# A change to a kernel

A Trainium2 kernel in Tile for eight cores. Each change is traced through the code before it is run; then its result is given, and at the end why.

## The inputs

From the reference program:

~~~python
kernel_name = 'mk_flamingo_gated_d1_seqx_r8_8afc83'
~~~

The reference program's inputs, by name, type and shape, before any split over the cores:

~~~text
x: bfloat16 [32, 56, 128]
ctx_1024: bfloat16 [32, 1500, 128]
g_xattn: bfloat16 [1]
g_ffn: bfloat16 [1]
L0_xattn_Wq: bfloat16 [128, 128]
L0_xattn_bq: bfloat16 [128]
L0_xattn_Wk: bfloat16 [128, 128]
L0_xattn_bk: bfloat16 [128]
L0_xattn_Wv: bfloat16 [128, 128]
L0_xattn_bv: bfloat16 [128]
L0_xattn_Wo: bfloat16 [128, 128]
L0_xattn_bo: bfloat16 [128]
L0_ffn_router_w: bfloat16 [160, 128]
L0_ffn_expert_bias: bfloat16 [160]
L0_ffn_w_gate: bfloat16 [160, 64, 128]
L0_ffn_w_down: bfloat16 [160, 128, 64]
L0_ffn_w_gate_shared: bfloat16 [64, 128]
L0_ffn_w_down_shared: bfloat16 [128, 64]
~~~

## The kernel

This version passes the check below.

~~~python
import numpy as np
import ml_dtypes
import concourse.tile as tile
from concourse import mybir, bass
BF = mybir.dt.bfloat16
F32 = mybir.dt.float32
AF = mybir.ActivationFunctionType
ALU = mybir.AluOpType
NB, T, C, D, H = 4, 56, 1500, 128, 16
KC, CW = 12, 125
HT = 112
NA, NBT = 168, 56
GROUPS = ((112, 0), (56, 112), (56, 168))
NE, NI = 160, 64
NJ = 80
def input_shard_spec():
    c = ("core_a", "core_b", "hbm")
    return {"x": (c, None, None), "ctx_1024": (c, None, None)}
def _consts():
    cb = np.zeros((128, 128 + 2 * T), np.float32)
    cb[:, :128] = np.eye(128)
    for s in range(2):
        for r in range(128):
            if s == 0 or r >= 32:
                cb[r, 128 + s * T + (s * 96 + r) % T] = 1.0
    cf = np.zeros((128, 8 + 64), np.float32)
    for p in range(128):
        cf[p, (p % 64) // 8] = 1.0 / np.sqrt(8.0)
        for s in range(2):
            h = (s * 96 + p) // T
            cf[p, 8 + s * 32 + h * 8:8 + s * 32 + h * 8 + 8] = 1.0
    return cb.astype(ml_dtypes.bfloat16), cf
def kernel(tc, ins, outs):
    nc = tc.nc
    cbn, cfn = _consts()
    cb_d = nc.inline_tensor(cbn, name="cst_bf")
    cf_d = nc.inline_tensor(cfn, name="cst_f32")
    with tc.sbuf_pool(name="sb", bufs=1) as sb, \
            tc.sbuf_pool(name="wk", bufs=2) as wk, \
            tc.tile_pool(name="dr", bufs=1, space=bass.MemoryType.DRAM) as dr, \
            tc.psum_pool(name="ps", bufs=3) as ps, \
            tc.psum_pool(name="ps1", bufs=1) as ps1:
        cst = sb.tile([128, 128 + 2 * T], BF, name="cst")
        cstf = sb.tile([128, 72], F32, name="cstf")
        ident = cst[:, 0:128]
        xs = sb.tile([HT, 2, D], BF, name="xs")
        xq = sb.tile([T, 2, D], BF, name="xq")
        wkT = sb.tile([128, 128], BF, name="wkT")
        wkn = sb.tile([128, 128], BF, name="wkn")
        kT = sb.tile([128, C + 3], BF, name="kT")
        QT = sb.tile([128, NB, H * T], BF, name="QT")
        wqT = sb.tile([128, 128], BF, name="wqT")
        wvT = sb.tile([128, 128], BF, name="wvT")
        woT = sb.tile([128, 128], BF, name="woT")
        ctxT = sb.tile([128, NB * C + 16], BF, name="ctxT")
        bqc = sb.tile([128, 1], BF, name="bqc")
        bvc = sb.tile([128, 1], BF, name="bvc")
        mhalf = sb.tile([128, 1], F32, name="mhalf")
        nc.vector.memset(mhalf[:], -0.5)
        zz = sb.tile([128, 512], BF, name="zz")
        nc.vector.memset(zz[:], 0.0)
        warm = sb.tile([128, 1], F32, name="warm")
        nc.scalar.activation(warm[:], mhalf[:], AF.Exp)
        nc.scalar.dma_start(out=xs[:], in_=ins["x"].rearrange("b t d -> (b t) d").rearrange("(h p) d -> p h d", p=HT))
        nc.gpsimd.dma_start(out=cst[:], in_=cb_d[:, :])
        cf = ins["ctx_1024"].rearrange("b c d -> (b c) d")
        rwT = sb.tile([128, NE], BF, name="rwT")
        wgsT = sb.tile([128, NI], BF, name="wgsT")
        wdsn = sb.tile([128, NI], BF, name="wdsn")
        wdsT = sb.tile([NI, 128], BF, name="wdsT")
        wgT = sb.tile([128, NE * NI], BF, name="wgT")
        wdn = sb.tile([128, NE, NI], BF, name="wdn")
        wdT = sb.tile([128, NJ, 128], BF, name="wdT")
        wg = ins["L0_ffn_w_gate"].rearrange("e i h -> (e i) h")
        wd = ins["L0_ffn_w_down"].rearrange("e h i -> h e i")
        def load_ctx(a, b):
            nc.sync.dma_start_transpose(out=ctxT[:, a:b], in_=cf[a:b, :])
        def load_wd(j):
            nc.sync.dma_start(out=wdn[:, j * 40:(j + 1) * 40, :], in_=wd[:, j * 40:(j + 1) * 40, :])
        load_ctx(0, 512)
        nc.sync.dma_start_transpose(out=wkT[:], in_=ins["L0_xattn_Wk"][:, :])
        nc.sync.dma_start_transpose(out=wqT[:], in_=ins["L0_xattn_Wq"][:, :])
        nc.gpsimd.dma_start(out=cstf[:], in_=cf_d[:, :])
        nc.gpsimd.dma_start(out=bqc[:], in_=ins["L0_xattn_bq"].rearrange("(p o) -> p o", o=1))
        load_ctx(512, 1504)
        nc.sync.dma_start_transpose(out=wvT[:], in_=ins["L0_xattn_Wv"][:, :])
        load_ctx(1504, 3008)
        load_wd(0)
        load_ctx(3008, 4512)
        load_wd(1)
        load_ctx(4512, 6000)
        load_wd(2)
        nc.sync.dma_start_transpose(out=woT[:], in_=ins["L0_xattn_Wo"][:, :])
        nc.sync.dma_start_transpose(out=rwT[:], in_=ins["L0_ffn_router_w"][:, :])
        nc.sync.dma_start_transpose(out=wgsT[:], in_=ins["L0_ffn_w_gate_shared"][:, :])
        nc.sync.dma_start(out=wdsn[:], in_=ins["L0_ffn_w_down_shared"][:, :])
        load_wd(3)
        for j in range(4):
            nc.sync.dma_start_transpose(out=wgT[:, j * 2560:(j + 1) * 2560], in_=wg[j * 2560:(j + 1) * 2560, :])
        for j in range(4):
            nc.sync.dma_start_transpose(out=wdT[:, j * 20:(j + 1) * 20, :],
                                        in_=wdn[:, j * 40:(j + 1) * 40, :].rearrange("h e i -> h (e i)"))
        V = sb.tile([CW, NB * KC, 4, 33], BF, name="V")
        nc.vector.memset(V[:, :, :, 32:33], 1.0)
        tg = sb.tile([128, 2], F32, name="tg")
        last = {}
        def layernorm(src, dst, n=HT):
            st = wk.tile([HT, 6], F32, name="st")
            mv = wk.tile([HT, 2], F32, name="mv")
            rs = wk.tile([HT, 1], F32, name="rs")
            nc.vector.bn_stats(out=st[0:n], in_=src)
            nc.vector.bn_aggr(out=mv[0:n], in_=st[0:n])
            nc.vector.tensor_scalar(rs[0:n], mv[0:n, 1:2], 1e-5, None, ALU.add)
            last["pow"] = nc.gpsimd.tensor_tensor(rs[0:n], rs[0:n], mhalf[0:n, :], ALU.pow)
            nc.vector.tensor_scalar(dst, src, mv[0:n, 0:1], rs[0:n], ALU.subtract, ALU.mult)
        xn1 = sb.tile([HT, 2, D], BF, name="xn1")
        xnT1 = sb.tile([128, 2, HT], BF, name="xnT1")
        qm = sb.tile([128, NB, 8 * T], BF, name="qm")
        def qt_norm(h):
            layernorm(xs[:, h, :], xn1[:, h, :])
        def qt_trans(h):
            p = ps1.tile([128, HT], BF, name="mt", tag="m")
            nc.tensor.transpose(p[:], xn1[:, h, :], ident[0:HT, 0:HT])
            nc.vector.tensor_copy(xnT1[:, h, :], p[:])
        def qt_proj(h):
            pq = ps1.tile([128, HT], F32, name="pq", tag="m")
            nc.tensor.matmul(pq[:], lhsT=wqT[:], rhs=xnT1[:, h, :], start=True, stop=True)
            for i in range(2):
                nc.vector.scalar_tensor_tensor(
                    qm[:, 2 * h + i, :].rearrange("p (j t) -> p j t", j=8),
                    pq[:, i * T:(i + 1) * T].unsqueeze(1).to_broadcast([128, 8, T]), bqc[:],
                    cstf[:, 0:8].unsqueeze(2).to_broadcast([128, 8, T]), ALU.add, ALU.mult)
        qt_norm(0)
        qt_norm(1)
        nc.gpsimd.dma_start(out=wkn[:], in_=ins["L0_xattn_Wk"][:, :])
        nc.gpsimd.dma_start(out=xq[:], in_=ins["x"].rearrange("b t d -> t b d")[:, 2:4, :])
        nc.gpsimd.dma_start(out=bvc[:], in_=ins["L0_xattn_bv"].rearrange("(p o) -> p o", o=1))
        rows = sb.tile([1, 128 + NE], BF, name="rows")
        nc.gpsimd.dma_start(out=rows[:, 0:128], in_=ins["L0_xattn_bo"].rearrange("(o p) -> o p", o=1))
        nc.gpsimd.dma_start(out=rows[:, 128:128 + NE], in_=ins["L0_ffn_expert_bias"].rearrange("(o p) -> o p", o=1))
        gg = sb.tile([128, 2], BF, name="gg")
        nc.gpsimd.dma_start(out=gg[:, 0:1], in_=ins["g_xattn"][:].partition_broadcast(128))
        nc.gpsimd.dma_start(out=gg[:, 1:2], in_=ins["g_ffn"][:].partition_broadcast(128))
        ones = sb.tile([1, 128], BF, name="ones")
        nc.gpsimd.memset(ones[:], 1.0)
        nc.gpsimd.memset(ctxT[:, NB * C:], 0.0)
        def make_k(n):
            lo, hi = (500 * n + 3 if n else 0), 500 * n + 503
            w = hi - lo
            if n:
                p = ps1.tile([128, 512], F32, name="pk", tag="m")
                nc.tensor.matmul(p[:, 0:w], lhsT=wkT[:], rhs=ctxT[:, lo:hi], start=True, stop=True)
                nc.vector.tensor_copy(kT[:, lo:hi], p[:, 0:w])
            else:
                p = ps.tile([128, 2, 512], F32, name="S", tag="S")
                nc.tensor.matmul(p[:, 0, 0:w], lhsT=wkT[:], rhs=ctxT[:, lo:hi], start=True, stop=True)
                nc.scalar.copy(kT[:, 0:256], p[:, 0, 0:256])
                nc.scalar.copy(kT[:, 256:w], p[:, 0, 256:w])
        def make_v(b, g):
            p = ps1.tile([128, 4, 128], F32, name="pv", tag="m")
            for i in range(4):
                c0 = b * C + (g * 4 + i) * CW
                nc.tensor.matmul(p[:, i, :], lhsT=ctxT[:, c0:c0 + 128], rhs=wvT[:], start=(i == 0), stop=True,
                                 skip_group_check=True)
            k0 = b * KC + g * 4
            nc.vector.tensor_copy(V[:, k0:k0 + 4, :, 0:32],
                                  p[0:CW, :, :].rearrange("p k (g j) -> p k g j", g=4))
        Ss, Es, Os = {}, {}, {}
        def make_q(b):
            p = ps.tile([128, 2, 512], F32, name="S", tag="S")
            for a in range(2):
                r = slice(64 * a, 64 * a + 64)
                nc.tensor.matmul(p[:, a, 0:448], lhsT=wkn[r, :], rhs=qm[r, b, :], start=True, stop=True)
            nc.vector.tensor_copy(QT[:, b, :].rearrange("p (a c) -> p a c", a=2), p[:, :, 0:448])
        def score(b, k):
            p = ps.tile([128, 2, 512], F32, name="S", tag="S")
            c0 = b * C + k * CW
            for a in range(2):
                if b == 0:
                    r = slice(64 * a, 64 * a + 64)
                    nc.tensor.matmul(p[:, a, 0:448], lhsT=kT[r, c0:c0 + 128], rhs=qm[r, 0, :], start=True, stop=True)
                else:
                    nc.tensor.matmul(p[:, a, 0:448], lhsT=ctxT[:, c0:c0 + 128],
                                     rhs=QT[:, b, a * 448:(a + 1) * 448], start=True, stop=True)
            Ss[b, k] = p
        def expo(b, k):
            e = wk.tile([128, H * T], BF, name="E", bufs=4)
            p = Ss.pop((b, k))
            nc.scalar.activation(e[0:CW, :].rearrange("p (a c) -> p a c", a=2), p[0:CW, :, 0:448], AF.Exp)
            Es[b, k] = e
        def av(b, k):
            if k == 0:
                Os[b] = ps1.tile([128, 8, 33], F32, name="O", tag="O")
            o, e = Os[b], Es.pop((b, k))
            for g in range(4):
                for s in range(2):
                    c0 = g * 224 + s * 96
                    nc.tensor.matmul(o[:, g * 2 + s, :], lhsT=e[0:CW, c0:c0 + 128], rhs=V[:, b * KC + k, g, :],
                                     start=(k == 0 and g == 0 and s == 0), stop=(k == KC - 1), skip_group_check=True)
        aT = sb.tile([128, NB * T], BF, name="aT")
        den = sb.tile([128, NB, 8], F32, name="den")
        oms = {}
        def finish(b):
            o = Os.pop(b)
            om = wk.tile([128, 2, 4, 32], BF, name="om")
            tmp = wk.tile([128, 4, 2, 32], F32, name="tmp")
            rec = wk.tile([128, 8], F32, name="rec")
            nc.vector.tensor_copy(den[:, b, :], o[:, :, 32])
            nc.vector.reciprocal(rec[:], den[:, b, :])
            o4 = o[:].rearrange("p (g s) j -> p g s j", s=2)
            msk = cstf[:, 8:72].rearrange("p (s j) -> p s j", s=2).unsqueeze(1).to_broadcast([128, 4, 2, 32])
            nc.vector.tensor_tensor(tmp[:], o4[:, :, :, 0:32], msk, ALU.mult)
            nc.vector.tensor_tensor(om[:].rearrange("p s g j -> p g s j"), tmp[:],
                                    rec[:].rearrange("p (g s) -> p g s", s=2).unsqueeze(3).to_broadcast([128, 4, 2, 32]),
                                    ALU.mult)
            oms[b] = om
        def finish2(b):
            om = oms.pop(b)
            pa = ps1.tile([128, T], F32, name="pa", tag="m")
            for s in range(2):
                nc.tensor.matmul(pa[:], lhsT=om[:, s, :, :].rearrange("p g j -> p (g j)"),
                                 rhs=cst[:, 128 + s * T:128 + (s + 1) * T], start=(s == 0), stop=(s == 1))
            nc.vector.tensor_scalar(aT[:, b * T:(b + 1) * T], pa[:], bvc[:], None, ALU.add)
        x2 = sb.tile([HT, 3, D], F32, name="x2")
        xT2 = sb.tile([128, 2, NB * T], BF, name="xT2")
        cbt = [sb.tile([128, NJ, n], BF, name=f"cbt{g}") for g, (n, _) in enumerate(GROUPS)]
        def boundary(g):
            n, t0 = GROUPS[g]
            xin = xs[:, 0, :] if g == 0 else xq[:, g - 1, :]
            py = ps1.tile([HT, 128], F32, name="py", tag="m")
            nc.tensor.matmul(py[0:n, :], lhsT=aT[:, t0:t0 + n], rhs=woT[:], start=True, stop=False)
            nc.tensor.matmul(py[0:n, :], lhsT=ones[:, 0:n], rhs=rows[:, 0:128], start=False, stop=True)
            nc.vector.scalar_tensor_tensor(x2[0:n, g, :], py[0:n, :], tg[0:n, 0:1], xin, ALU.mult, ALU.add)
            xn = wk.tile([HT, D], F32, name="xn")
            hl = wk.tile([HT, 2, D], BF, name="hl")
            layernorm(x2[0:n, g, :], xn[0:n, :], n)
            nc.vector.tensor_copy(hl[0:n, 0, :], xn[0:n, :])
            nc.vector.tensor_tensor(hl[0:n, 1, :], xn[0:n, :], hl[0:n, 0, :], ALU.subtract)
            yield
            pt = ps1.tile([128, 2, HT], BF, name="pt", tag="m")
            for i in range(2):
                nc.tensor.transpose(pt[:, i, 0:n], hl[0:n, i, :], ident[0:n, 0:n])
            nc.vector.tensor_copy(xT2[:, :, t0:t0 + n], pt[:, :, 0:n])
            yield
            pr = ps1.tile([HT, NE], F32, name="pr", tag="m")
            nc.tensor.matmul(pr[0:n, :], lhsT=xT2[:, 0, t0:t0 + n], rhs=rwT[:], start=True, stop=False)
            nc.tensor.matmul(pr[0:n, :], lhsT=xT2[:, 1, t0:t0 + n], rhs=rwT[:], start=False, stop=False)
            nc.tensor.matmul(pr[0:n, :], lhsT=ones[:, 0:n], rhs=rows[:, 128:128 + NE], start=False, stop=True)
            yield
            pb = wk.tile([HT, NE], F32, name="pb")
            nc.scalar.activation(pb[0:n], pr[0:n, :], AF.Tanh, scale=0.5)
            nc.vector.tensor_scalar(pb[0:n], pb[0:n], 1.0, 0.5, ALU.add, ALU.mult)
            m8 = wk.tile([HT, 8], F32, name="m8")
            nc.vector.max(out=m8[0:n], in_=pb[0:n])
            rest = wk.tile([HT, NE], F32, name="rest")
            nc.vector.match_replace(out=rest[0:n], in_to_replace=m8[0:n], in_values=pb[0:n], imm_value=0.0)
            sm = wk.tile([HT, 1], F32, name="sm")
            nc.vector.reduce_sum(out=sm[0:n], in_=m8[0:n], axis=mybir.AxisListType.X)
            nc.vector.tensor_scalar(sm[0:n], sm[0:n], 1e-9, None, ALU.add)
            rw = wk.tile([HT, 1], F32, name="rw")
            nc.vector.reciprocal(rw[0:n], sm[0:n])
            nc.vector.tensor_tensor(rest[0:n], pb[0:n], rest[0:n], ALU.subtract)
            cm = wk.tile([HT, NE], BF, name="cm")
            nc.vector.tensor_scalar(cm[0:n], rest[0:n], rw[0:n], 2.5, ALU.mult, ALU.mult)
            yield
            pc = ps1.tile([128, 2, HT], BF, name="pc", tag="m")
            nc.tensor.transpose(pc[:, 0, 0:n], cm[0:n, 0:128], ident[0:n, 0:n])
            nc.tensor.transpose(pc[0:32, 1, 0:n], cm[0:n, 128:160], ident[0:n, 0:n])
            ct = wk.tile([128, 2, HT], BF, name="ct")
            nc.vector.tensor_copy(ct[:, 0, 0:n], pc[:, 0, 0:n])
            nc.vector.tensor_copy(ct[0:32, 1, 0:n], pc[0:32, 1, 0:n])
            cd = dr.tile([2, NJ, n], BF, name=f"cd{g}")
            cde = cd[:].rearrange("a j t -> j a t")
            nc.sync.dma_start(out=cde[0:64], in_=ct[:, 0, 0:n])
            nc.sync.dma_start(out=cde[64:80], in_=ct[0:32, 1, 0:n])
            for q in range(2):
                for e in range(2):
                    nc.sync.dma_start(out=cbt[g][64 * e:64 * e + 64, q * 40:(q + 1) * 40, :],
                                                  in_=cd[:][e, q * 40:(q + 1) * 40, :].partition_broadcast(64))
            yield
        h1 = [sb.tile([128, NJ * NA], BF, name="h1a"), sb.tile([128, NJ * NBT], BF, name="h1b")]
        hs = sb.tile([NI, NB * T], BF, name="hs")
        xo = sb.tile([HT, 3, D], BF, name="xo")
        PARTS = ((NA, 0, 3), (NBT, 168, 8))
        units_of = [[(u, min(u + 2 * cpb, NJ)) for u in range(0, NJ, 2 * cpb)] for _, _, cpb in PARTS]
        Gs = {}
        def gate(h, u):
            n, t0, cpb = PARTS[h]
            ja, jb = units_of[h][u]
            p = ps.tile([128, 2, 512], F32, name="S", tag="S")
            for j in range(ja, jb):
                i = j - ja
                nc.tensor.matmul(p[:, i // cpb, (i % cpb) * n:(i % cpb + 1) * n], lhsT=wgT[:, j * 128:(j + 1) * 128],
                                 rhs=xT2[:, 0, t0:t0 + n], start=(i % cpb == 0), stop=True, skip_group_check=True)
            Gs[h, u] = p
        def gate_act(h, u):
            n, t0, cpb = PARTS[h]
            ja, jb = units_of[h][u]
            p = Gs.pop((h, u))
            hv = h1[h][:, ja * n:jb * n]
            if jb - ja > cpb:
                nc.scalar.activation(hv.rearrange("p (a c) -> p a c", a=2), p[:, :, 0:cpb * n], AF.Silu)
            else:
                nc.scalar.activation(hv, p[:, 0, 0:(jb - ja) * n], AF.Silu)
            if h == 0:
                hv3 = hv.rearrange("p (j t) -> p j t", t=n)
                nc.vector.tensor_tensor(hv3[:, :, 0:112], hv3[:, :, 0:112], cbt[0][:, ja:jb, :], ALU.mult)
                nc.vector.tensor_tensor(hv3[:, :, 112:168], hv3[:, :, 112:168], cbt[1][:, ja:jb, :], ALU.mult)
            else:
                nc.vector.tensor_tensor(hv, hv, cbt[2][:, ja:jb, :].rearrange("p j t -> p (j t)"), ALU.mult)
        def gate_shared(h):
            n, t0, _ = PARTS[h]
            p = ps1.tile([NI, NA], F32, name="psh", tag="m")
            nc.tensor.matmul(p[:, 0:n], lhsT=wgsT[:], rhs=xT2[:, 0, t0:t0 + n], start=True, stop=True)
            nc.scalar.activation(hs[:, t0:t0 + n], p[:, 0:n], AF.Silu)
        Ys = {}
        def down(h, u):
            n, t0, _ = PARTS[h]
            if u == 0:
                Ys[h] = ps1.tile([128, NA], F32, name="Y", tag="O")
                nc.tensor.matmul(Ys[h][:, 0:n], lhsT=wdsT[:], rhs=hs[:, t0:t0 + n], start=True, stop=False)
            for j in range(*units_of[h][u]):
                nc.tensor.matmul(Ys[h][:, 0:n], lhsT=wdT[:, j, :], rhs=h1[h][:, j * n:(j + 1) * n],
                                 start=False, stop=(j == NJ - 1))
        yT = sb.tile([128, NB * T], BF, name="yT")
        every = [sb.tile([n, 8, D], BF, name=f"every{g}") for g, (n, _) in enumerate(GROUPS)]
        ob = outs[0].rearrange("(r b) t d -> b t r d", r=8)
        def final(h):
            n, t0, _ = PARTS[h]
            if h == 0:
                tc.hold_ready_signals([list(range(8))], last["pow"].ins)
            nc.vector.tensor_scalar(yT[:, t0:t0 + n], Ys[h][:, 0:n], tg[:, 1:2], None, ALU.mult)
            for g in ((0, 1), (2,))[h]:
                m, c0 = GROUPS[g]
                pf = ps1.tile([HT, D], F32, name="pf", tag="m")
                nc.tensor.matmul(pf[0:m, :], lhsT=yT[:, c0:c0 + m], rhs=ident, start=True, stop=True)
                nc.vector.tensor_tensor(xo[0:m, g, :], pf[0:m, :], x2[0:m, g, :], ALU.add)
                with tc.collective(replica_groups=[list(range(8))], shared_outs=[every[g][:]], sems=1) as cc:
                    (recv,) = cc.sems
                    cc.remote_dma_broadcast_einops(every[g][:], xo[0:m, g, :], remote_sem=recv,
                                                   repeat="R p f -> S p R f")
                    cc.wait_inc(recv, 16, acquire=[every[g][:]])
                if g == 0:
                    for b in range(2):
                        nc.sync.dma_start(out=ob[b], in_=every[0][b * T:(b + 1) * T])
                else:
                    nc.sync.dma_start(out=ob[g + 1], in_=every[g][:])
        ET = mybir.EngineType
        units = [(b, k) for b in range(NB) for k in range(KC)]
        NU = len(units)
        def tr_wds():
            pw = ps1.tile([NI, 128], BF, name="pw", tag="m")
            nc.tensor.transpose(pw[:], wdsn[:], ident)
            nc.vector.tensor_copy(wdsT[:], pw[:])
        def tanh_g():
            nc.scalar.activation(tg[:], gg[:], AF.Tanh)
        jobs = {}
        def at(u, f, *a):
            jobs.setdefault(u, []).append(lambda: f(*a))
        at(0, make_k, 1)
        at(1, make_v, 0, 0)
        at(3, make_k, 2)
        at(4, make_v, 0, 1)
        at(4, tanh_g)
        at(5, qt_trans, 1)
        at(6, make_v, 0, 2)
        at(7, make_q, 1)
        at(8, make_v, 1, 0)
        at(10, qt_proj, 1)
        at(12, make_v, 1, 1)
        at(14, make_v, 1, 2)
        at(15, finish2, 0)
        at(16, tr_wds)
        at(18, make_q, 2)
        at(19, make_v, 2, 0)
        at(21, make_v, 2, 1)
        at(23, make_v, 2, 2)
        at(27, finish2, 1)
        at(31, make_q, 3)
        bg = [boundary(g) for g in range(3)]
        step = lambda g: next(bg[g])
        for u in (28, 32, 34, 36, 39):
            at(u, step, 0)
        at(30, make_v, 3, 0)
        at(33, make_v, 3, 1)
        at(37, make_v, 3, 2)
        at(40, finish2, 2)
        for u in (41, 43, 44, 45, 47):
            at(u, step, 1)
        for u, f in ((50, finish2), ):
            at(u, f, 3)
        for u in (51, 53, 54, 55, 57):
            at(u, step, 2)
        ffn = [(h, u) for h in range(2) for u in range(len(units_of[h]))]
        NF = len(ffn)
        def dummy(n, cols):
            p = ps1.tile([128, 512], F32, name="wu", tag="O")
            for _ in range(n):
                nc.tensor.matmul(p[:, 0:cols], lhsT=zz[:, 0:128], rhs=zz[:, 0:cols], start=True, stop=True)
        with tc.manual_schedule(engines={ET.PE, ET.Activation}):
            dummy(7, 512)
            make_k(0)
            dummy(2, 512)
            qt_trans(0)
            dummy(1, 256)
            qt_proj(0)
            dummy(2, 384)
            score(*units[0])
            score(*units[1])
            for u in range(NU):
                expo(*units[u])
                if u + 2 < NU:
                    score(*units[u + 2])
                else:
                    gate(*ffn[u + 2 - NU])
                if u >= 2:
                    av(*units[u - 2])
                    if units[u - 2][1] == KC - 1:
                        finish(units[u - 2][0])
                for f in jobs.get(u, ()):
                    f()
            gate_shared(0)
            av(*units[NU - 2])
            av(*units[NU - 1])
            finish(NB - 1)
            gate(*ffn[2])
            for i in range(NF):
                gate_act(*ffn[i])
                for f in jobs.get(NU + i, ()):
                    f()
                if i + 3 < NF:
                    gate(*ffn[i + 3])
                if ffn[i] == (1, 0):
                    gate_shared(1)
                if i > 1:
                    down(*ffn[i - 2])
                    if ffn[i - 1][0] == 1 and ffn[i - 2][0] == 0:
                        final(0)
            down(*ffn[NF - 2])
            down(*ffn[NF - 1])
            final(1)
~~~

## The check

Each version is built for the chip and then run in the instruction-level simulator with its race detector on. The run must end, and the outputs must be finite and agree with the reference within bounds. A version can fail by a data race, a semaphore race, a deadlock, NaN or inf, wrong values, a read of memory that it has not written, or a refusal by the build. The simulator fills memory that was never written with NaN and refuses most reads of bytes that still belong to an earlier tile. Tile gives a tile its slot at its first write; tiles of one tag take their slots in the order in which the code first writes them, while other ready work may be reordered; a deadlock over slots is found when the kernel is built. The race detector takes semaphore waits and drains, with what follows from them, as order. Queue order serves between TensorE's matmuls and transposes, except in the row-tile case below; on another engine it does not order a compute instruction's write after an earlier compute instruction's read, whatever the distance. It also counts as data races, when nothing orders them, two engines on one PSUM bank and 32-partition quadrant, reads included; two matmuls from different row tiles of one tiling mode into one bank and quadrant; and two Pool instructions in which different Q7 cores both read or both write the same 16 partitions, the cores being counted from each operand's start partition. A wait on an engine's compute instruction covers its earlier compute instructions. Most reads of SBUF or PSUM bytes last written under another tensor's name are refused, padding included.

## Change 1, to the kernel above

~~~diff
--- before.py
+++ after.py
@@ -313,38 +313,42 @@
             p = ps1.tile([NI, NA], F32, name="psh", tag="m")
             nc.tensor.matmul(p[:, 0:n], lhsT=wgsT[:], rhs=xT2[:, 0, t0:t0 + n], start=True, stop=True)
             nc.scalar.activation(hs[:, t0:t0 + n], p[:, 0:n], AF.Silu)
-        Ys = {}
-        def down(h, u):
+        Ys = []
+        def down_shared(h):
             n, t0, _ = PARTS[h]
-            if u == 0:
-                Ys[h] = ps1.tile([128, NA], F32, name="Y", tag="O")
-                nc.tensor.matmul(Ys[h][:, 0:n], lhsT=wdsT[:], rhs=hs[:, t0:t0 + n], start=True, stop=False)
+            if h == 0:
+                Ys.append(ps1.tile([128, NB * T], F32, name="Y", tag="O"))
+            nc.tensor.matmul(Ys[0][:, t0:t0 + n], lhsT=wdsT[:], rhs=hs[:, t0:t0 + n], start=(h == 0), stop=False,
+                             skip_group_check=True)
+        def down(g, u):
+            m, c0 = GROUPS[g]
+            h = g // 2
+            n, t0, _ = PARTS[h]
             for j in range(*units_of[h][u]):
-                nc.tensor.matmul(Ys[h][:, 0:n], lhsT=wdT[:, j, :], rhs=h1[h][:, j * n:(j + 1) * n],
-                                 start=False, stop=(j == NJ - 1))
+                o = j * n + c0 - t0
+                nc.tensor.matmul(Ys[0][:, c0:c0 + m], lhsT=wdT[:, j, :], rhs=h1[h][:, o:o + m],
+                                 start=False, stop=(j == NJ - 1), skip_group_check=True)
         yT = sb.tile([128, NB * T], BF, name="yT")
         every = [sb.tile([n, 8, D], BF, name=f"every{g}") for g, (n, _) in enumerate(GROUPS)]
         ob = outs[0].rearrange("(r b) t d -> b t r d", r=8)
-        def final(h):
-            n, t0, _ = PARTS[h]
-            if h == 0:
+        def final(g):
+            m, c0 = GROUPS[g]
+            if g == 0:
                 tc.hold_ready_signals([list(range(8))], last["pow"].ins)
-            nc.vector.tensor_scalar(yT[:, t0:t0 + n], Ys[h][:, 0:n], tg[:, 1:2], None, ALU.mult)
-            for g in ((0, 1), (2,))[h]:
-                m, c0 = GROUPS[g]
-                pf = ps1.tile([HT, D], F32, name="pf", tag="m")
-                nc.tensor.matmul(pf[0:m, :], lhsT=yT[:, c0:c0 + m], rhs=ident, start=True, stop=True)
-                nc.vector.tensor_tensor(xo[0:m, g, :], pf[0:m, :], x2[0:m, g, :], ALU.add)
-                with tc.collective(replica_groups=[list(range(8))], shared_outs=[every[g][:]], sems=1) as cc:
-                    (recv,) = cc.sems
-                    cc.remote_dma_broadcast_einops(every[g][:], xo[0:m, g, :], remote_sem=recv,
-                                                   repeat="R p f -> S p R f")
-                    cc.wait_inc(recv, 16, acquire=[every[g][:]])
-                if g == 0:
-                    for b in range(2):
-                        nc.sync.dma_start(out=ob[b], in_=every[0][b * T:(b + 1) * T])
-                else:
-                    nc.sync.dma_start(out=ob[g + 1], in_=every[g][:])
+            nc.vector.tensor_scalar(yT[:, c0:c0 + m], Ys[0][:, c0:c0 + m], tg[:, 1:2], None, ALU.mult)
+            pf = ps1.tile([HT, D], F32, name="pf", tag="m")
+            nc.tensor.matmul(pf[0:m, :], lhsT=yT[:, c0:c0 + m], rhs=ident, start=True, stop=True)
+            nc.vector.tensor_tensor(xo[0:m, g, :], pf[0:m, :], x2[0:m, g, :], ALU.add)
+            with tc.collective(replica_groups=[list(range(8))], shared_outs=[every[g][:]], sems=1) as cc:
+                (recv,) = cc.sems
+                cc.remote_dma_broadcast_einops(every[g][:], xo[0:m, g, :], remote_sem=recv,
+                                               repeat="R p f -> S p R f")
+                cc.wait_inc(recv, 16, acquire=[every[g][:]])
+            if g == 0:
+                for b in range(2):
+                    nc.sync.dma_start(out=ob[b], in_=every[0][b * T:(b + 1) * T])
+            else:
+                nc.sync.dma_start(out=ob[g + 1], in_=every[g][:])
         ET = mybir.EngineType
         units = [(b, k) for b in range(NB) for k in range(KC)]
         NU = len(units)
@@ -357,39 +361,38 @@
         jobs = {}
         def at(u, f, *a):
             jobs.setdefault(u, []).append(lambda: f(*a))
-        at(0, make_k, 1)
-        at(1, make_v, 0, 0)
+        at(0, make_v, 0, 0)
+        at(1, make_k, 1)
         at(3, make_k, 2)
         at(4, make_v, 0, 1)
         at(4, tanh_g)
-        at(5, qt_trans, 1)
-        at(6, make_v, 0, 2)
+        at(6, qt_trans, 1)
         at(7, make_q, 1)
-        at(8, make_v, 1, 0)
-        at(10, qt_proj, 1)
-        at(12, make_v, 1, 1)
-        at(14, make_v, 1, 2)
-        at(15, finish2, 0)
-        at(16, tr_wds)
+        at(8, make_v, 0, 2)
+        at(9, make_v, 1, 0)
+        at(11, qt_proj, 1)
+        at(13, make_v, 1, 1)
+        at(15, make_v, 1, 2)
+        at(17, finish2, 0)
         at(18, make_q, 2)
         at(19, make_v, 2, 0)
         at(21, make_v, 2, 1)
         at(23, make_v, 2, 2)
-        at(27, finish2, 1)
-        at(31, make_q, 3)
+        at(25, tr_wds)
+        at(28, finish2, 1)
+        at(30, make_q, 3)
         bg = [boundary(g) for g in range(3)]
         step = lambda g: next(bg[g])
-        for u in (28, 32, 34, 36, 39):
+        for u in (30, 34, 36, 37, 40):
             at(u, step, 0)
-        at(30, make_v, 3, 0)
-        at(33, make_v, 3, 1)
-        at(37, make_v, 3, 2)
-        at(40, finish2, 2)
-        for u in (41, 43, 44, 45, 47):
+        at(31, make_v, 3, 0)
+        at(32, make_v, 3, 1)
+        at(39, make_v, 3, 2)
+        at(42, finish2, 2)
+        for u in (44, 47, 49, 50, 53):
             at(u, step, 1)
-        for u, f in ((50, finish2), ):
-            at(u, f, 3)
-        for u in (51, 53, 54, 55, 57):
+        at(51, finish2, 3)
+        for u in (52, 56, 57, 58, 61):
             at(u, step, 2)
         ffn = [(h, u) for h in range(2) for u in range(len(units_of[h]))]
         NF = len(ffn)
@@ -424,18 +427,31 @@
             av(*units[NU - 1])
             finish(NB - 1)
             gate(*ffn[2])
+            nA = len(units_of[0])
+            d1 = list(range(nA))
+            down_shared(0)
             for i in range(NF):
                 gate_act(*ffn[i])
                 for f in jobs.get(NU + i, ()):
                     f()
+                if i == 11:
+                    gate_shared(1)
                 if i + 3 < NF:
                     gate(*ffn[i + 3])
-                if ffn[i] == (1, 0):
-                    gate_shared(1)
-                if i > 1:
-                    down(*ffn[i - 2])
-                    if ffn[i - 1][0] == 1 and ffn[i - 2][0] == 0:
-                        final(0)
-            down(*ffn[NF - 2])
-            down(*ffn[NF - 1])
-            final(1)
+                if 2 <= i < nA + 2:
+                    down(0, i - 2)
+                if i == nA:
+                    down_shared(1)
+                if i == nA + 1:
+                    final(0)
+                if i >= 9:
+                    for _ in range(2):
+                        if d1:
+                            down(1, d1.pop(0))
+                if i == nA + 2:
+                    final(1)
+                if i >= nA + 2:
+                    down(2, i - 2 - nA)
+            down(2, NF - 2 - nA)
+            down(2, NF - 1 - nA)
+            final(2)
~~~

### Trace

1. Hunks in order.
- `Ys` becomes a list holding one PSUM tile `[128, NB * T]` F32, tag "O". `down_shared(h)` makes the shared-expert matmul, with `start=(h == 0)`.
- `down(g, u)` works per group `g` on columns `c0:c0+m`.
- `final(g)` runs once per group, with its own yT columns, pf, collective and output DMA.
- The `at(...)` table is retimed: make_v, make_k, qt_trans, qt_proj, finish2, tr_wds, make_q and the three boundary step lists.
- The tail loop: `down_shared(0)` before it, `gate_shared(1)` at i == 11, `down(1, ...)` drained from `d1` two at a time, finals at i = 14+1, 14+2 and the end.

2. The merged Y tile. 224 fp32 columns are 896 bytes, inside one 2 KiB bank. `down_shared(0)` has start=True on columns 0:168. The Trainium skill's PSUM page states that first_mm clears the bits of the whole bank over the written quadrants, so columns 168:224 have clear bits. `down_shared(1)`, start=False, then overwrites there, and later matmuls accumulate. Does any later start=True land in this bank? Only `dummy` and `av` use tag "O", and both are issued earlier. This closes on `start=(h == 0)`.

3. Bank sharing between VectorE and TensorE. `final(0)` reads `Ys[0][:, 0:112]` while `down(1, ...)` and `down(2, ...)` write other columns of the same bank. Both go through one tile, and Tile serializes any same-bank pair of two engines within a tensor. That costs time only.

4. Unit counts. PARTS[0] has cpb 3, so 6 chunks a unit: 0, 6, ..., 78, giving 14 units. PARTS[1] has cpb 8: 0, 16, ..., 64, giving 5. NF = 19 and nA = 14.
- `down(0, i-2)` runs i = 2..15, units 0..13; `final(0)` comes at i = 15, after unit 13.
- `d1` drains at i = 9..15: units 0,1 at 9, units 6,7 at 12, units 12,13 at 15. Unit 13's `gate_act` was at i = 13. `final(1)` is at 16.
- `down(2, ...)`: units 0, 1, 2 at i = 16, 17, 18, then 3 and 4 after the loop, then `final(2)`.
The operand slice for g = 1, j = 79 is o = 79*168 + 112 = 13384, ending at 13440 = 80*168. It is in bounds.

5. Attention jobs. Does any consumer precede its producer?
- kT: score k = 4 reads columns 500:628 and is issued at u = 2; `make_k(1)` is now at u = 1. Score k = 8 is issued at u = 6; `make_k(2)` is at 3.
- V: av(0,0) at u = 2, make_v at 0; av(0,4) at 6, make_v at 4; av(0,8) at 10, make_v at 8; av(1,0) at 14, make_v at 9; av(1,4) at 18, make_v at 13; av(1,8) at 22, make_v at 15. For b = 3, av starts at 38, 42 and 46, with make_v at 31, 32 and 39.
- QT: scores of b = 1, 2, 3 are first issued at 10, 22 and 34, make_q at 7, 18 and 30. `qt_trans(1)` at 6 and `qt_proj(1)` at 11 precede make_q(2).
- finish runs at u = 13, 25, 37 and after the main loop; finish2 at 17, 28, 42 and 51.
All of these hold.

6. Boundary steps. `boundary` has five sections, each ended by `yield`: section 0 writes x2 and hl, section 1 writes `xT2[:, :, t0:t0 + n]`, section 2 router logits, section 3 weights, section 4 writes `cbt[g]`. Group 0 runs at 30, 34, 36, 37, 40; it needs aT 0:112, finished at 17 and 28. Both its products are ready before u = 46.

7. Group 1 runs at 44, 47, 49, 50, 53. Section 1, the only writer of `xT2[:, :, 112:168]`, is the job at u = 47. Who reads these columns first? In the main loop `if u + 2 < NU` fails first at u = 46, giving `gate(*ffn[0])`, that is h = 0. It uses `n, t0 = 168, 0` and `rhs=xT2[:, 0, t0:t0 + n]`, columns 0:168. That matmul is coded at u = 46; `gate(*ffn[1])` at u = 47 also comes before the jobs of that trip. The write is coded after both. Before the change section 1 was at u = 43, so the order held.

8. Could Tile move the write ahead? Dependencies follow the order of the code: a later write of those bytes becomes a write after a read and waits for the matmul. PE is also under `manual_schedule`, and the transposes feeding the write sit on PE after the gate at u = 46. So columns 112:168 are never written when gate(0,0) reads them. xT2 is a bufs=1 tile with no memset.

9. The same group's `cbt[1]`. Section 4 is now at u = 53, which is i = 5 of the tail. `gate_act(*ffn[0])` at i = 0 has h == 0 and reads `cbt[1][:, ja:jb, :]` with ja:jb = 0:6. No line writes `cbt[1]` before that, so the tile has not even had its first write. Units 0 to 5 all read it before the DMA of i = 5, since `gate_act` precedes the jobs in a trip. Formerly section 4 ran at u = 47, before the tail. This is a second read of unwritten memory.

10. Group 2 for comparison: steps at 52, 56, 57, 58, 61. finish2(3) is at 51. xT2 columns 168:224 are written at i = 8, and read at i = 11 by `gate_shared(1)` and `gate(*ffn[14])`. `cbt[2]` is written at i = 13 and read at i = 14. `hs` of part 1 is written at i = 11, and `down_shared(1)` is at i = 14. All in order.

11. Weighing. The Y merge, the finals and the attention retiming hold. The fault is the delay of group 1's boundary past its readers: `gate(0,0)` and `gate(0,1)` read xT2 columns 112:168 before u = 47, and six `gate_act` calls read `cbt[1]` before u = 53. It is certain on every schedule. The forecast is a refused read of never-written memory. The `cbt[1]` read, before any first write, may be reported already at the build, and NaN would be the consequence if the reads were let through.

Verdict before the run: it reads memory that it has not written, or goes out of bounds (chance of passing: 3 in 100).

### Result

The version read memory that it had not written, or went out of bounds.

~~~text
concourse.bass_interp.WorkerFailure: Worker process crashed during simulation: 1 (exit code 1), 2 (exit code 1), 3 (exit code 1), 4 (exit code 1), 5 (exit code 1), 6 (exit code 1), 7 (exit code 1), 8 (exit code 1)
Worker 1 raised RuntimeError: Attempt to read data for sbuf tensor xT2_200 (id: 47) accessed memory that's partially uninitialized
(The other workers' errors are in this exception's `raised`, and on stderr.)
~~~

## Trying a fix

Step 7 found it: the message's `xT2_200` (id 47) is `xT2`, partly uninitialized in columns 112:168, on every worker's schedule. Step 9's `cbt[1]` needs the same mending. Group 1's sections must follow `finish2(2)` at 42, with section 1 by 45 and section 4 by 47.

~~~diff
--- before.py
+++ after.py
@@ -390,5 +390,5 @@
         at(39, make_v, 3, 2)
         at(42, finish2, 2)
-        for u in (44, 47, 49, 50, 53):
+        for u in (43, 44, 45, 46, 47):
             at(u, step, 1)
         at(51, finish2, 3)
~~~

Section 0 at 43 finds `aT` written, section 1 at 44 precedes the first gate at 46, and section 4 at 47 precedes `gate_act` at 48. No other tag "m" tile falls between `pr` at 45 and its read at 46. The remaining risk is the hidden tail: the merged `Ys` bank with partial accumulation groups and three finals. Its counts and written-bits hold, so passing is likely. Chance of passing: 89 in 100.

The patched version passed the check.

The run confirms that group 1's new job list ends the failure and hid no further fault; it was not run on a chip. The patch cures both reads by order of code. It gives up the later, wider spacing: section 4 is back at u = 47. Section 4 could stay at u = 53 if the `cbt[1]` multiplies of units 0 to 5 were moved after it and ahead of the first `down(1, ...)` at i = 9; section 1 would still have to precede the gate at u = 46. "on every worker's schedule" rests on the code; the message prints Worker 1's error alone.

## Why change 1 failed

The deciding rule comes from the code's order: a tile read before its only write gets no wait on that write. In the main loop a trip's gate is coded before its jobs, so a job in the same trip is already too late. The message names no reader; it is likely `gate(*ffn[0])`. The original had the same gate-before-jobs order; section 1 at u = 43 protected it.

A chip would be harmed (not run): by the code the matmul would take whatever bytes SBUF held, spoiling group 1's rows.

The trace in hindsight. The forecast was right. Step 7 decided it, and step 8 ruled out that the scheduler brings the write forward.

The result settles step 11's doubt about which report comes first: the simulation stops on `xT2`, not the build on `cbt[1]`. Step 9's second fault was real in the code, but no run shows it alone.

Step 8's remark on `manual_schedule` is not needed; the write-after-read dependency alone suffices there.

To carry over. When a hand-placed job table is retimed, find for each producer moved later the first trip whose operand slice touches any of its columns, counting the order inside a trip. A reader that spans two groups needs both groups' writes.
